# A change to a kernel

A Trainium2 kernel in raw Bass. Each change is traced through the code before it is run; then its result is given, and at the end why.

## The inputs

From the reference program:

~~~python
kernel_name = 'mk_adj_seq_d2_adj_r2_1bf499'
~~~

The reference program's inputs, by name, type and shape:

~~~text
x: float32 [32, 256, 256]
adj: int32 [32, 256, 256]
L0_gnn_Wq: float32 [256, 256]
L0_gnn_Wk: float32 [256, 256]
L0_gnn_Wv: float32 [256, 256]
L0_gnn_Wo: float32 [256, 256]
L0_gnn_bo: float32 [256]
L0_gnn_gamma: float32 [256]
L0_gnn_beta: float32 [256]
L1_gnn_Wq: float32 [256, 256]
L1_gnn_Wk: float32 [256, 256]
L1_gnn_Wv: float32 [256, 256]
L1_gnn_Wo: float32 [256, 256]
L1_gnn_bo: float32 [256]
L1_gnn_gamma: float32 [256]
L1_gnn_beta: float32 [256]
~~~

## The kernel

This version passes the check below.

~~~python
from contextlib import ExitStack
import concourse.bass as bass
from concourse import mybir
F32 = mybir.dt.float32
F32R = mybir.dt.float32r
BF16 = mybir.dt.bfloat16
I32 = mybir.dt.int32
ALU = mybir.AluOpType
ACT = mybir.ActivationFunctionType
P = 128
EPS = 1e-5
MASKED = 2.0 ** 127
LAYERS = 2
FACTORS = ("WqT", "WkT", "WvT", "Wo")
WARM_UP = 5
DMA = 16
class Item:
    def __init__(self, layer, n, b, n2, n4, b4, round, mask):
        self.layer, self.n, self.b = layer, n, b
        self.n2, self.n4, self.b4, self.round = n2, n4, b4, round
        self.mask = mask
def item_order(graphs):
    order = [(0, b) for b in range(5)] + [(1, 0), (1, 1)]
    for b in range(5, graphs - 1):
        order += [(0, b), (1, b - 3)]
    return order[:-1] + [(0, graphs - 1)] + [(1, b) for b in range(graphs - 5, graphs)]
def gnn_two_layers(nc, x, x_t, adj, weights, out):
    B, L, D = x.shape
    LC, DC = L // P, D // P
    assert (LC, DC) == (2, 2)
    ORDER = item_order(B)
    ITEMS = len(ORDER)
    POS = {pair: k for k, pair in enumerate(ORDER)}
    FIRST, BODY = 9, 8
    TURNS = (ITEMS - FIRST - 9) // BODY
    assert all(ORDER[k + BODY * t] == (ORDER[k][0], ORDER[k][1] + BODY // 2 * t)
               for k in range(FIRST - 2, FIRST + BODY + 2) for t in range(TURNS))
    SPARE, SPARE_MASK = (0, B - 5), 4
    DRAIN = 2
    SCALE = -1.0 / float(D) ** 0.5
    ROOT_D = float(D) ** 0.5
    def item(k, turn):
        if not 0 <= k < ITEMS:
            return None
        layer, b = ORDER[k]
        return Item(layer, n=turn * BODY + k, b=turn * (BODY // 2) + b, n2=k % 2, n4=k % 4, b4=b % 4,
                    round=turn + b // 4, mask=SPARE_MASK if b in SPARE and isinstance(turn, int) else b % 4)
    def wait_items(eng, sem, it, lag=0):
        if isinstance(it.n, int) and it.n - lag + 1 <= 0:
            return
        eng.wait_ge(sem, it.n + (1 - lag))
    def run_slots(eng, slot):
        for k in range(FIRST):
            slot(k, 0)
        with eng.Fori(0, TURNS) as turn:
            for k in range(FIRST, FIRST + BODY):
                slot(k, turn)
        for k in range(FIRST + BODY * TURNS, ITEMS + DRAIN):
            slot(k, 0)
    with ExitStack() as ctx:
        def sb(name, shape, dt=F32):
            return ctx.enter_context(nc.sbuf_tensor(name, shape, dt))
        def bank(name):
            return ctx.enter_context(nc.psum_tensor(name, [P, 2, 256], F32))
        def sem(name):
            return ctx.enter_context(nc.semaphore(name))
        ident = sb("ident", [P, P])
        minus_half = sb("minus_half", [P, LC])
        d_eps = sb("d_eps", [P, LC])
        a_hi = [sb(f"a_hi{l}", [P, DC, D], F32R) for l in range(LAYERS)]
        a_lo = [sb(f"a_lo{l}", [P, DC, D], F32R) for l in range(LAYERS)]
        hc_hi = [[sb(f"hc_hi{l}{i}", [P, DC, 2, L], F32R) for i in range(2)] for l in range(LAYERS)]
        hc_lo = [[sb(f"hc_lo{l}{i}", [P, DC, 2, L], F32R) for i in range(2)] for l in range(LAYERS)]
        bo = [sb(f"bo{l}", [P, D]) for l in range(LAYERS)]
        gamma = [sb(f"gamma{l}", [P, D]) for l in range(LAYERS)]
        beta = [sb(f"beta{l}", [P, D]) for l in range(LAYERS)]
        w_in = {(l, w): sb(f"w_{w}{l}", [P, DC, D]) for l in range(LAYERS) for w in FACTORS}
        xt_in = [sb(f"xt_in{i}", [P, DC, L]) for i in range(4)]
        x_in = [sb(f"x_in{i}", [P, LC, D]) for i in range(4)]
        adj_in = [sb(f"adj_in{i}", [P, LC, L], I32) for i in range(4)]
        mask = [sb(f"mask{i}", [P, LC, L], BF16) for i in range(5)]
        x_mid = [sb(f"x_mid{i}", [P, LC, D]) for i in range(4)]
        x_out = sb("x_out", [P, LC, D])
        xt_hi = [sb(f"xt_hi{i}", [P, DC, L], F32R) for i in range(4)]
        xt_lo = [sb(f"xt_lo{i}", [P, DC, L], F32R) for i in range(4)]
        v_hi = [sb(f"v_hi{i}", [P, LC, D], F32R) for i in range(2)]
        v_lo = [sb(f"v_lo{i}", [P, LC, D], F32R) for i in range(2)]
        prob = sb("prob", [P, LC, L])
        pt_hi = sb("pt_hi", [P, LC, L], F32R)
        pt_lo = sb("pt_lo", [P, LC, L], F32R)
        x_bias = [sb(f"x_bias{i}", [P, LC, D]) for i in range(2)]
        y = [sb(f"y{i}", [P, LC, D]) for i in range(2)]
        centred = [sb(f"centred{i}", [P, LC, D]) for i in range(2)]
        normal = [sb(f"normal{i}", [P, LC, D]) for i in range(2)]
        square = [sb(f"square{i}", [P, LC, D]) for i in range(2)]
        neg_max = [sb(f"neg_max{i}", [P, LC]) for i in range(2)]
        row_sum = [sb(f"row_sum{i}", [P, LC]) for i in range(2)]
        row_inv = [sb(f"row_inv{i}", [P, LC]) for i in range(2)]
        y_sum = [sb(f"y_sum{i}", [P, LC]) for i in range(2)]
        neg_mean = [sb(f"neg_mean{i}", [P, LC]) for i in range(2)]
        square_sum = [sb(f"square_sum{i}", [P, LC]) for i in range(2)]
        var_eps = [sb(f"var_eps{i}", [P, LC]) for i in range(2)]
        rstd = [sb(f"rstd{i}", [P, LC]) for i in range(2)]
        ps_xt, ps_h, ps_pt, ps_o, ps_w0, ps_w1 = (
            bank(n) for n in ("ps_xt", "ps_h", "ps_pt", "ps_o", "ps_w0", "ps_w1"))
        ps_sv = ctx.enter_context(nc.psum_tensor("ps_sv", [P, LC, 2, L], F32))
        ps_v = ps_sv[:, :, 1, :]
        ps_w = [ps_w0, ps_w1]
        qk_loaded = [sem(f"qk_loaded{l}") for l in range(LAYERS)]
        vo_loaded = [sem(f"vo_loaded{l}") for l in range(LAYERS)]
        vec_loaded = [sem(f"vec_loaded{l}") for l in range(LAYERS)]
        xt_loaded = [sem(f"xt_loaded{i}") for i in range(4)]
        x_loaded = [sem(f"x_loaded{i}") for i in range(4)]
        adj_loaded = [sem(f"adj_loaded{i}") for i in range(4)]
        stored = sem("stored")
        ident_zero, ident_done, consts_done, gamma_done = (
            sem(n) for n in ("ident_zero", "ident_done", "consts_done", "gamma_done"))
        w_psum, w_hi_done, w_lo_done, c_copied = (
            sem(n) for n in ("w_psum", "w_hi_done", "w_lo_done", "c_copied"))
        h_psum, pt_psum, o_psum = (sem(n) for n in ("h_psum", "pt_psum", "o_psum"))
        sv_psum = [sem(f"sv_psum{c}") for c in range(LC)]
        s_masked = [sem(f"s_masked{c}") for c in range(LC)]
        xt_hi_done, h_hi_done, v_hi_done, pt_hi_done = (
            sem(n) for n in ("xt_hi_done", "h_hi_done", "v_hi_done", "pt_hi_done"))
        xt_lo_done, h_lo_done, v_lo_done, pt_lo_done = (
            sem(n) for n in ("xt_lo_done", "h_lo_done", "v_lo_done", "pt_lo_done"))
        prob_done, inv_done, y_done, mean_done, square_done = (
            sem(n) for n in ("prob_done", "inv_done", "y_done", "mean_done", "square_done"))
        x_bias_done, centred_done, var_done, rstd_done, normal_done = (
            sem(n) for n in ("x_bias_done", "centred_done", "var_done", "rstd_done", "normal_done"))
        mask_done, xt_psum, mid_done, out_done = (sem(n) for n in ("mask_done", "xt_psum", "mid_done", "out_done"))
        last_done = sem("last_done")
        x_rows = x.rearrange("b (c p) d -> b p c d", p=P)
        xt_rows = x_t.rearrange("b (c p) l -> b p c l", p=P)
        adj_rows = adj.rearrange("b (c p) m -> b p c m", p=P)
        out_rows = out.rearrange("b (c p) d -> b p c d", p=P)
        block = ctx.enter_context(nc.Block())
        @block.sync
        def _(sp):
            def load(dst, src, loaded):
                sp.dma_start(dst[:], src).then_inc(loaded, DMA)
            def load_weight(l, w, loaded):
                load(w_in[l, w], weights[l, w].rearrange("(c p) n -> p c n", p=P), loaded[l])
            load_weight(0, "WqT", qk_loaded)
            load_weight(0, "WkT", qk_loaded)
            load(xt_in[0], xt_rows[0], xt_loaded[0])
            load_weight(0, "WvT", vo_loaded)
            load_weight(0, "Wo", vo_loaded)
            load(xt_in[1], xt_rows[1], xt_loaded[1])
            load(adj_in[0], adj_rows[0], adj_loaded[0])
            load(adj_in[1], adj_rows[1], adj_loaded[1])
            load(x_in[0], x_rows[0], x_loaded[0])
            for l in range(LAYERS):
                for tile, name in ((bo, "bo"), (gamma, "gamma"), (beta, "beta")):
                    load(tile[l], weights[l, name].partition_broadcast(P), vec_loaded[l])
                if l == 0:
                    for w in FACTORS:
                        load_weight(1, w, qk_loaded if w in ("WqT", "WkT") else vo_loaded)
                    load(x_in[1], x_rows[1], x_loaded[1])
                    for b in range(2, 4):
                        load(xt_in[b], xt_rows[b], xt_loaded[b])
                        load(adj_in[b], adj_rows[b], adj_loaded[b])
                        load(x_in[b], x_rows[b], x_loaded[b])
            def slot(k, turn):
                old = item(k - 2, turn)
                if old is not None and old.layer == 0 and ORDER[k - 2][1] + 4 < B:
                    wait_items(sp, xt_lo_done, old)
                    load(xt_in[old.b4], xt_rows[old.b + 4], xt_loaded[old.b4])
                    wait_items(sp, x_bias_done, old)
                    load(x_in[old.b4], x_rows[old.b + 4], x_loaded[old.b4])
                    sp.wait_ge(mask_done, old.b + 1)
                    load(adj_in[old.b4], adj_rows[old.b + 4], adj_loaded[old.b4])
                if old is not None and old.layer == 1 and k - 2 < ITEMS - 1:
                    sp.wait_ge(out_done, old.b + 1)
                    sp.dma_start(out_rows[old.b], x_out[:]).then_inc(stored, DMA)
            run_slots(sp, slot)
            sp.wait_ge(stored, DMA * (B - 1))
            for c in range(LC):
                sp.wait_ge(last_done, c + 1)
                sp.dma_start(out_rows[B - 1][:, c, :], x_out[:, c, :]).then_inc(stored, DMA)
            sp.wait_ge(stored, DMA * (B - 1 + LC))
        @block.tensor
        def _(pe):
            def transpose4(dst, src):
                for f in range(2):
                    for r in range(2):
                        last = nc.tensor.transpose(dst[:, f, r * P:(r + 1) * P], src[:, r, f * P:(f + 1) * P],
                                                   ident[:])
                return last
            def product(dst, lhs_hi, lhs_lo, rhs_hi, rhs_lo):
                for r in range(2):
                    rows = slice(r * P, (r + 1) * P)
                    terms = [(h, g, f) for f in range(2)
                             for h, g in ((lhs_lo, rhs_hi), (lhs_hi, rhs_lo), (lhs_hi, rhs_hi))]
                    for i, (h, g, f) in enumerate(terms):
                        last = nc.tensor.matmul(dst[:, r, :], h[:, f, rows], g[:, f, :],
                                                start=(i == 0), stop=(i == len(terms) - 1))
                return last
            def combine_weights(l, i):
                lhs, rhs, loaded = ("WkT", "WqT", qk_loaded) if i == 0 else ("WvT", "Wo", vo_loaded)
                pe.wait_ge(loaded[l], 2 * DMA)
                if l > 0:
                    pe.wait_ge(w_lo_done, 2 * (l - 1) + i + 1)
                for r in range(2):
                    for f in range(2):
                        last = nc.tensor.matmul(ps_w[i][:, r, :], w_in[l, lhs][:, f, r * P:(r + 1) * P],
                                                w_in[l, rhs][:, f, :], start=(f == 0), stop=(f == 1))
                last.then_inc(w_psum, 1)
            pe.wait_ge(ident_done, 1)
            for i in range(WARM_UP):
                nc.tensor.matmul(ps_xt[:, 0, 0:P], ident[:], ident[:], start=True, stop=True)
            combine_weights(0, 0)
            combine_weights(0, 1)
            def project(it, k):
                if k == 0 or k == POS[1, 0]:
                    pe.wait_ge(w_lo_done, 1 if k == 0 else 2 * LAYERS)
                wait_items(pe, xt_lo_done, it)
                wait_items(pe, h_lo_done, it, lag=1)
                product(ps_h, a_hi[it.layer], a_lo[it.layer], xt_hi[it.n4], xt_lo[it.n4]).then_inc(h_psum, 1)
            def scores_and_values(it, k):
                if k == 0:
                    pe.wait_ge(w_lo_done, 2)
                elif k == 1 or k == POS[1, 0]:
                    pe.wait_ge(c_copied, 2 if k == 1 else 2 * LAYERS)
                wait_items(pe, h_lo_done, it)
                wait_items(pe, v_lo_done, it, lag=1)
                xh, xl, hh, hl = xt_hi[it.n4], xt_lo[it.n4], hc_hi[it.layer][it.n2], hc_lo[it.layer][it.n2]
                for c in range(LC):
                    rows = slice(c * P, (c + 1) * P)
                    terms = [(u, w, f) for f in range(DC) for u, w in ((xl, hh), (xh, hl), (xh, hh))]
                    for i, (u, w, f) in enumerate(terms):
                        last = nc.tensor.matmul(ps_sv[:, c, :, :], u[:, f, rows], w[:, f, :, :],
                                                start=(i == 0), stop=(i == len(terms) - 1))
                    last.then_inc(sv_psum[c], 1)
            def slot(k, turn):
                it, before, after, later = (item(k + d, turn) for d in (0, -1, 1, 2))
                if after is not None:
                    project(after, k + 1)
                if k in (1, 2):
                    combine_weights(1, k - 1)
                if before is not None:
                    wait_items(pe, prob_done, before)
                    transpose4(ps_pt, prob).then_inc(pt_psum, 1)
                if later is not None and later.layer == 1:
                    pe.wait_ge(mid_done, later.b + 1)
                    transpose4(ps_xt, x_mid[later.b4]).then_inc(xt_psum, 1)
                if it is not None:
                    scores_and_values(it, k)
                if before is not None:
                    wait_items(pe, pt_lo_done, before)
                    wait_items(pe, v_lo_done, before)
                    wait_items(pe, y_done, before, lag=1)
                    product(ps_o, pt_hi, pt_lo, v_hi[before.n2], v_lo[before.n2]).then_inc(o_psum, 1)
            project(item(0, 0), 0)
            run_slots(pe, slot)
        @block.scalar
        def _(act):
            def split_weights(l):
                act.wait_ge(w_psum, 2 * l + 1)
                nc.scalar.activation(a_hi[l][:], ps_w[0][:], ACT.Copy, scale=SCALE).then_inc(w_hi_done, 1)
                act.wait_ge(w_psum, 2 * l + 2)
                nc.scalar.activation(hc_hi[l][0][:, :, 1, :], ps_w[1][:], ACT.Copy).then_inc(w_hi_done, 1)
            def high_half(it, psum_ready, dst, src, done):
                wait_items(act, psum_ready, it)
                nc.scalar.activation(dst, src, ACT.Copy).then_inc(done, 1)
            def high_half_of_x(it):
                wait_items(act, sv_psum[1], it, lag=4)
                if it.layer == 1:
                    act.wait_ge(xt_psum, it.b + 1)
                    src = ps_xt
                else:
                    act.wait_ge(xt_loaded[it.b4], it.round * DMA + DMA)
                    src = xt_in[it.b4]
                nc.scalar.activation(xt_hi[it.n4][:], src[:], ACT.Copy).then_inc(xt_hi_done, 1)
            def high_half_of_h(it):
                high_half(it, h_psum, hc_hi[it.layer][it.n2][:, :, 0, :], ps_h[:], h_hi_done)
            def slot(k, turn):
                it, before, after, later, old = (item(k + d, turn) for d in (0, -1, 1, 2, -2))
                if later is not None and later.layer == 0:
                    high_half_of_x(later)
                if after is not None:
                    high_half_of_h(after)
                if before is not None:
                    high_half(before, pt_psum, pt_hi[:], ps_pt[:], pt_hi_done)
                if old is not None:
                    wait_items(act, mean_done, old)
                    for c in range(LC):
                        last = nc.scalar.activation(square[old.n2][:, c, :], y[old.n2][:, c, :], ACT.Square,
                                                    bias=neg_mean[old.n2][:, c:c + 1],
                                                    accum_out=square_sum[old.n2][:, c:c + 1])
                    last.then_inc(square_done, 1)
                if later is not None and later.layer == 1:
                    high_half_of_x(later)
                if k == 2:
                    split_weights(1)
                if it is not None:
                    for c in range(LC):
                        wait_items(act, s_masked[c], it)
                        last = nc.scalar.activation(prob[:, c, :], ps_sv[:, c, 0, :], ACT.Exp, scale=-1.0,
                                                    bias=neg_max[it.n2][:, c:c + 1],
                                                    accum_out=row_sum[it.n2][:, c:c + 1])
                    last.then_inc(prob_done, 1)
                    high_half(it, sv_psum[1], v_hi[it.n2][:], ps_v, v_hi_done)
            high_half_of_x(item(0, 0))
            high_half_of_x(item(1, 0))
            split_weights(0)
            high_half_of_h(item(0, 0))
            run_slots(act, slot)
        @block.vector
        def _(dve):
            nc.vector.memset(minus_half[:], -0.5).then_inc(consts_done, 1)
            nc.vector.memset(d_eps[:], D * EPS).then_inc(consts_done, 1)
            def split_weights(l):
                for i, (hi, lo, scale) in enumerate(((a_hi[l][:], a_lo[l][:], SCALE),
                                                     (hc_hi[l][0][:, :, 1, :], hc_lo[l][0][:, :, 1, :], 1.0))):
                    dve.wait_ge(w_hi_done, 2 * l + i + 1)
                    nc.vector.scalar_tensor_tensor(lo, ps_w[i][:], scale, hi.bitcast(F32),
                                                   ALU.mult, ALU.subtract).then_inc(w_lo_done, 1)
            def low_half(it, hi_done, dst, src, hi, done):
                wait_items(dve, hi_done, it)
                nc.vector.tensor_tensor(dst, src, hi.bitcast(F32), ALU.subtract).then_inc(done, 1)
            def low_half_of_h(it):
                low_half(it, h_hi_done, hc_lo[it.layer][it.n2][:, :, 0, :], ps_h[:],
                         hc_hi[it.layer][it.n2][:, :, 0, :], h_lo_done)
            def mask_scores(it, before, c):
                if it is not None:
                    wait_items(dve, sv_psum[c], it)
                    dve.wait_ge(mask_done, it.b + 1)
                if before is not None:
                    last = nc.vector.reciprocal(row_inv[before.n2][:, c:c + 1], row_sum[before.n2][:, c:c + 1])
                    if c == LC - 1:
                        last.then_inc(inv_done, 1)
                if it is not None:
                    nc.vector.tensor_tensor_reduce(out=ps_sv[:, c, 0, :], in0=ps_sv[:, c, 0, :],
                                                   in1=mask[it.mask][:, c, :], scale=1.0, scalar=3.0e38,
                                                   op0=ALU.add, op1=ALU.min,
                                                   accum_out=neg_max[it.n2][:, c:c + 1]).then_inc(s_masked[c], 1)
            def slot(k, turn):
                it, before, after, later, old = (item(k + d, turn) for d in (0, -1, 1, 2, -2))
                if old is not None:
                    wait_items(dve, square_done, old, lag=2)
                    wait_items(dve, inv_done, old)
                    wait_items(dve, o_psum, old)
                    wait_items(dve, x_bias_done, old)
                    for c in range(LC):
                        last = nc.vector.scalar_tensor_tensor(y[old.n2][:, c, :], ps_o[:, c, :],
                                                              row_inv[old.n2][:, c:c + 1], x_bias[old.n2][:, c, :],
                                                              ALU.mult, ALU.add, accum_out=y_sum[old.n2][:, c:c + 1])
                    last.then_inc(y_done, 1)
                    wait_items(dve, y_done, old)
                    nc.vector.tensor_scalar(neg_mean[old.n2][:], y_sum[old.n2][:], -1.0 / D, None,
                                            ALU.mult).then_inc(mean_done, 1)
                if after is not None:
                    low_half_of_h(after)
                if before is not None:
                    low_half(before, pt_hi_done, pt_lo[:], ps_pt[:], pt_hi[:], pt_lo_done)
                mask_scores(it, before, 0)
                if later is not None and later.layer == 1:
                    low_half(later, xt_hi_done, xt_lo[later.n4][:], ps_xt[:], xt_hi[later.n4][:], xt_lo_done)
                mask_scores(it, before, 1)
                if old is not None:
                    wait_items(dve, normal_done, old, lag=2)
                    if k - 2 in (0, POS[1, 0]):
                        dve.wait_ge(gamma_done, ORDER[k - 2][0] + 1)
                    wait_items(dve, mean_done, old)
                    for c in range(LC):
                        last = nc.vector.scalar_tensor_tensor(centred[old.n2][:, c, :], y[old.n2][:, c, :],
                                                              neg_mean[old.n2][:, c:c + 1], gamma[old.layer][:],
                                                              ALU.add, ALU.mult)
                    last.then_inc(centred_done, 1)
                    if k - 2 == ITEMS - 1:
                        wait_items(dve, rstd_done, old)
                        wait_items(dve, centred_done, old)
                        dve.wait_ge(stored, old.b * DMA)
                        for c in range(LC):
                            nc.vector.scalar_tensor_tensor(x_out[:, c, :], centred[old.n2][:, c, :],
                                                           rstd[old.n2][:, c:c + 1], beta[1][:], ALU.mult,
                                                           ALU.add).then_inc(last_done, 1)
                if k == 2:
                    split_weights(1)
                if it is not None:
                    low_half(it, v_hi_done, v_lo[it.n2][:], ps_v, v_hi[it.n2][:], v_lo_done)
                if after is not None and after.layer == 0:
                    make_mask(after)
            def make_mask(it):
                dve.wait_ge(adj_loaded[it.b4], it.round * DMA + DMA)
                nc.vector.tensor_scalar(mask[it.mask][:], adj_in[it.b4][:], 0.0, MASKED, ALU.is_equal,
                                        ALU.mult).then_inc(mask_done, 1)
            split_weights(0)
            low_half_of_h(item(0, 0))
            make_mask(item(0, 0))
            run_slots(dve, slot)
        @block.gpsimd
        def _(pool):
            nc.gpsimd.memset(ident[:], 0.0).then_inc(ident_zero, 1)
            pool.wait_ge(ident_zero, 1)
            nc.gpsimd.affine_select(out=ident[:], in_=ident[:], compare_op=ALU.not_equal, fill=1.0, base=0,
                                    pattern=[[-1, P]], channel_multiplier=1).then_inc(ident_done, 1)
            def scale_gamma(l):
                pool.wait_ge(vec_loaded[l], 3 * DMA)
                nc.gpsimd.tensor_scalar(gamma[l][:], gamma[l][:], ROOT_D, 0.0, ALU.mult,
                                        ALU.add).then_inc(gamma_done, 1)
            def per_row(tile):
                return tile[:].unsqueeze(1).to_broadcast([P, LC, D])
            def low_half_of_x(it):
                wait_items(pool, xt_hi_done, it)
                nc.gpsimd.tensor_tensor(xt_lo[it.n4][:], xt_in[it.b4][:], xt_hi[it.n4][:].bitcast(F32),
                                        ALU.subtract).then_inc(xt_lo_done, 1)
            low_half_of_x(item(0, 0))
            low_half_of_x(item(1, 0))
            def copy_c(l):
                pool.wait_ge(w_lo_done, 2 * l + 2)
                for halves in (hc_hi[l], hc_lo[l]):
                    nc.gpsimd.tensor_copy(halves[1][:, :, 1, :], halves[0][:, :, 1, :].bitcast(F32)).then_inc(c_copied, 1)
            copy_c(0)
            scale_gamma(0)
            pool.wait_ge(consts_done, 2)
            def slot(k, turn):
                it, later, old = item(k, turn), item(k + 2, turn), item(k - 2, turn)
                if later is not None and later.layer == 0:
                    low_half_of_x(later)
                if old is not None:
                    wait_items(pool, square_done, old)
                    nc.gpsimd.tensor_tensor(var_eps[old.n2][:], square_sum[old.n2][:], d_eps[:],
                                            ALU.add).then_inc(var_done, 1)
                    wait_items(pool, var_done, old)
                    nc.gpsimd.tensor_tensor(rstd[old.n2][:], var_eps[old.n2][:], minus_half[:],
                                            ALU.pow).then_inc(rstd_done, 1)
                if it is not None:
                    if it.layer == 0:
                        pool.wait_ge(x_loaded[it.b4], it.round * DMA + DMA)
                    else:
                        pool.wait_ge(mid_done, it.b + 1)
                    wait_items(pool, y_done, it, lag=2)
                    src = x_in[it.b4] if it.layer == 0 else x_mid[it.b4]
                    nc.gpsimd.tensor_tensor(x_bias[it.n2][:], src[:], per_row(bo[it.layer]),
                                            ALU.add).then_inc(x_bias_done, 1)
                if old is not None and k - 2 < ITEMS - 1:
                    z = normal[old.n2]
                    wait_items(pool, rstd_done, old)
                    wait_items(pool, centred_done, old)
                    nc.gpsimd.tensor_tensor(z[:], centred[old.n2][:],
                                            rstd[old.n2][:].unsqueeze(2).to_broadcast([P, LC, D]),
                                            ALU.mult).then_inc(normal_done, 1)
                    wait_items(pool, normal_done, old)
                    if old.layer == 0:
                        if ORDER[k - 2][1] >= 4:
                            pool.wait_ge(xt_psum, old.b - 3)
                        nc.gpsimd.tensor_tensor(x_mid[old.b4][:], z[:], per_row(beta[0]), ALU.add).then_inc(mid_done, 1)
                    else:
                        if not isinstance(old.b, int) or old.b > 0:
                            pool.wait_ge(stored, old.b * DMA)
                        nc.gpsimd.tensor_tensor(x_out[:], z[:], per_row(beta[1]), ALU.add).then_inc(out_done, 1)
                if k == 1:
                    scale_gamma(1)
                if k == 2:
                    copy_c(1)
            run_slots(pool, slot)
_VECTORS = ("bo", "gamma", "beta")
def kernel(**inputs):
    import numpy as _np
    import concourse.bacc as _bacc
    from concourse import mybir as _mybir
    from concourse.bass_utils import run_bass_kernel_spmd as _run
    nc = _bacc.Bacc("TRN2", target_bir_lowering=False, num_devices=1)
    arrays = {}
    def dram_in(name, a):
        a = _np.ascontiguousarray(a)
        arrays[f"in_{name}_dram"] = a
        return nc.dram_tensor(f"in_{name}_dram", a.shape, _mybir.dt.from_np(a.dtype), kind="ExternalInput").ap()
    x, adj = dram_in("x", inputs["x"]), dram_in("adj", inputs["adj"])
    x_t = dram_in("x_t", _np.transpose(inputs["x"], (0, 2, 1)))
    weights = {}
    for l in range(LAYERS):
        for w in FACTORS:
            a = inputs[f"L{l}_gnn_{w[:2]}"]
            weights[l, w] = dram_in(f"L{l}_{w}", _np.transpose(a) if w.endswith("T") else a)
        for w in _VECTORS:
            weights[l, w] = dram_in(f"L{l}_{w}", inputs[f"L{l}_gnn_{w}"])
    out = nc.dram_tensor("out_dram", inputs["x"].shape, _mybir.dt.float32, kind="ExternalOutput").ap()
    gnn_two_layers(nc, x, x_t, adj, weights, out)
    r = _run(nc, [arrays], core_ids=[0])
    return r.results[0]["out_dram"]
~~~

## The check

Each version is built for the chip and then run in the instruction-level simulator with its race detector on. The run must end, and the outputs must be finite and agree with the reference within bounds. A version can fail by a data race, a semaphore race, a deadlock, NaN or inf, wrong values, a read of memory that it has not written, or a refusal by the build. The simulator fills memory that was never written with NaN and refuses most reads of bytes that still belong to an earlier tile. The race detector takes semaphore waits and drains, with what follows from them, as order. Queue order serves between TensorE's matmuls and transposes, except in the row-tile case below; on another engine it does not order a compute instruction's write after an earlier compute instruction's read, whatever the distance. It also counts as data races, when nothing orders them, two engines on one PSUM bank and 32-partition quadrant, reads included; two matmuls from different row tiles of one tiling mode into one bank and quadrant; and two Pool instructions in which different Q7 cores both read or both write the same 16 partitions, the cores being counted from each operand's start partition. A wait on an engine's compute instruction covers its earlier compute instructions. Most reads of SBUF or PSUM bytes last written under another tensor's name are refused, padding included.

## Change 1, to the kernel above

~~~diff
--- before.py
+++ after.py
@@ -101,11 +101,10 @@
         square_sum = [sb(f"square_sum{i}", [P, LC]) for i in range(2)]
         var_eps = [sb(f"var_eps{i}", [P, LC]) for i in range(2)]
         rstd = [sb(f"rstd{i}", [P, LC]) for i in range(2)]
-        ps_xt, ps_h, ps_pt, ps_o, ps_w0, ps_w1 = (
-            bank(n) for n in ("ps_xt", "ps_h", "ps_pt", "ps_o", "ps_w0", "ps_w1"))
-        ps_sv = ctx.enter_context(nc.psum_tensor("ps_sv", [P, LC, 2, L], F32))
-        ps_v = ps_sv[:, :, 1, :]
-        ps_w = [ps_w0, ps_w1]
+        ps_xt, ps_h, ps_pt, ps_o = (bank(n) for n in ("ps_xt", "ps_h", "ps_pt", "ps_o"))
+        ps_sv = [ctx.enter_context(nc.psum_tensor(f"ps_sv{i}", [P, LC, 2, L], F32)) for i in range(2)]
+        ps_w = [[ps_sv[1][:, 0], ps_sv[1][:, 1]], [ps_xt[:], ps_sv[0][:, 0]]]
+        last_out = normal[(ITEMS - 1) % 2]
         qk_loaded = [sem(f"qk_loaded{l}") for l in range(LAYERS)]
         vo_loaded = [sem(f"vo_loaded{l}") for l in range(LAYERS)]
         vec_loaded = [sem(f"vec_loaded{l}") for l in range(LAYERS)]
@@ -115,8 +114,7 @@
         stored = sem("stored")
         ident_zero, ident_done, consts_done, gamma_done = (
             sem(n) for n in ("ident_zero", "ident_done", "consts_done", "gamma_done"))
-        w_psum, w_hi_done, w_lo_done, c_copied = (
-            sem(n) for n in ("w_psum", "w_hi_done", "w_lo_done", "c_copied"))
+        w_psum, w_hi_done, w_lo_done = (sem(n) for n in ("w_psum", "w_hi_done", "w_lo_done"))
         h_psum, pt_psum, o_psum = (sem(n) for n in ("h_psum", "pt_psum", "o_psum"))
         sv_psum = [sem(f"sv_psum{c}") for c in range(LC)]
         s_masked = [sem(f"s_masked{c}") for c in range(LC)]
@@ -134,6 +132,8 @@
         xt_rows = x_t.rearrange("b (c p) l -> b p c l", p=P)
         adj_rows = adj.rearrange("b (c p) m -> b p c m", p=P)
         out_rows = out.rearrange("b (c p) d -> b p c d", p=P)
+        def h_bank(k):
+            return ps_xt if k == 1 else ps_h
         block = ctx.enter_context(nc.Block())
         @block.sync
         def _(sp):
@@ -141,26 +141,37 @@
                 sp.dma_start(dst[:], src).then_inc(loaded, DMA)
             def load_weight(l, w, loaded):
                 load(w_in[l, w], weights[l, w].rearrange("(c p) n -> p c n", p=P), loaded[l])
+            def load_xt(b):
+                load(xt_in[b], xt_rows[b], xt_loaded[b])
+            def load_adj(b):
+                load(adj_in[b], adj_rows[b], adj_loaded[b])
+            def load_x(b):
+                load(x_in[b], x_rows[b], x_loaded[b])
+            def load_vectors(l):
+                for tile, name in ((bo, "bo"), (gamma, "gamma"), (beta, "beta")):
+                    load(tile[l], weights[l, name].partition_broadcast(P), vec_loaded[l])
             load_weight(0, "WqT", qk_loaded)
             load_weight(0, "WkT", qk_loaded)
-            load(xt_in[0], xt_rows[0], xt_loaded[0])
+            load_xt(0)
             load_weight(0, "WvT", vo_loaded)
             load_weight(0, "Wo", vo_loaded)
-            load(xt_in[1], xt_rows[1], xt_loaded[1])
-            load(adj_in[0], adj_rows[0], adj_loaded[0])
-            load(adj_in[1], adj_rows[1], adj_loaded[1])
-            load(x_in[0], x_rows[0], x_loaded[0])
-            for l in range(LAYERS):
-                for tile, name in ((bo, "bo"), (gamma, "gamma"), (beta, "beta")):
-                    load(tile[l], weights[l, name].partition_broadcast(P), vec_loaded[l])
-                if l == 0:
-                    for w in FACTORS:
-                        load_weight(1, w, qk_loaded if w in ("WqT", "WkT") else vo_loaded)
-                    load(x_in[1], x_rows[1], x_loaded[1])
-                    for b in range(2, 4):
-                        load(xt_in[b], xt_rows[b], xt_loaded[b])
-                        load(adj_in[b], adj_rows[b], adj_loaded[b])
-                        load(x_in[b], x_rows[b], x_loaded[b])
+            load_xt(1)
+            load_adj(0)
+            load_xt(2)
+            load_x(0)
+            load_weight(1, "WqT", qk_loaded)
+            load_weight(1, "WkT", qk_loaded)
+            load_vectors(0)
+            load_adj(1)
+            load_xt(3)
+            load_x(1)
+            load_adj(2)
+            load_weight(1, "WvT", vo_loaded)
+            load_weight(1, "Wo", vo_loaded)
+            load_x(2)
+            load_adj(3)
+            load_x(3)
+            load_vectors(1)
             def slot(k, turn):
                 old = item(k - 2, turn)
                 if old is not None and old.layer == 0 and ORDER[k - 2][1] + 4 < B:
@@ -174,10 +185,9 @@
                     sp.wait_ge(out_done, old.b + 1)
                     sp.dma_start(out_rows[old.b], x_out[:]).then_inc(stored, DMA)
             run_slots(sp, slot)
-            sp.wait_ge(stored, DMA * (B - 1))
             for c in range(LC):
                 sp.wait_ge(last_done, c + 1)
-                sp.dma_start(out_rows[B - 1][:, c, :], x_out[:, c, :]).then_inc(stored, DMA)
+                sp.dma_start(out_rows[B - 1][:, c, :], last_out[:, c, :]).then_inc(stored, DMA)
             sp.wait_ge(stored, DMA * (B - 1 + LC))
         @block.tensor
         def _(pe):
@@ -199,11 +209,13 @@
             def combine_weights(l, i):
                 lhs, rhs, loaded = ("WkT", "WqT", qk_loaded) if i == 0 else ("WvT", "Wo", vo_loaded)
                 pe.wait_ge(loaded[l], 2 * DMA)
-                if l > 0:
-                    pe.wait_ge(w_lo_done, 2 * (l - 1) + i + 1)
+                if (l, i) == (1, 0):
+                    pe.wait_ge(h_lo_done, 2)
+                if (l, i) == (1, 1):
+                    pe.wait_ge(v_lo_done, 3)
                 for r in range(2):
                     for f in range(2):
-                        last = nc.tensor.matmul(ps_w[i][:, r, :], w_in[l, lhs][:, f, r * P:(r + 1) * P],
+                        last = nc.tensor.matmul(ps_w[l][i][:, r, :], w_in[l, lhs][:, f, r * P:(r + 1) * P],
                                                 w_in[l, rhs][:, f, :], start=(f == 0), stop=(f == 1))
                 last.then_inc(w_psum, 1)
             pe.wait_ge(ident_done, 1)
@@ -213,35 +225,41 @@
             combine_weights(0, 1)
             def project(it, k):
                 if k == 0 or k == POS[1, 0]:
-                    pe.wait_ge(w_lo_done, 1 if k == 0 else 2 * LAYERS)
+                    pe.wait_ge(w_lo_done, 1 if k == 0 else 4)
                 wait_items(pe, xt_lo_done, it)
                 wait_items(pe, h_lo_done, it, lag=1)
-                product(ps_h, a_hi[it.layer], a_lo[it.layer], xt_hi[it.n4], xt_lo[it.n4]).then_inc(h_psum, 1)
+                product(h_bank(k), a_hi[it.layer], a_lo[it.layer], xt_hi[it.n4], xt_lo[it.n4]).then_inc(h_psum, 1)
             def scores_and_values(it, k):
                 if k == 0:
                     pe.wait_ge(w_lo_done, 2)
-                elif k == 1 or k == POS[1, 0]:
-                    pe.wait_ge(c_copied, 2 if k == 1 else 2 * LAYERS)
+                elif k == 1:
+                    pe.wait_ge(w_lo_done, 3)
+                elif k == 4:
+                    pe.wait_ge(w_lo_done, 6)
                 wait_items(pe, h_lo_done, it)
-                wait_items(pe, v_lo_done, it, lag=1)
+                wait_items(pe, v_lo_done, it, lag=2)
                 xh, xl, hh, hl = xt_hi[it.n4], xt_lo[it.n4], hc_hi[it.layer][it.n2], hc_lo[it.layer][it.n2]
                 for c in range(LC):
                     rows = slice(c * P, (c + 1) * P)
                     terms = [(u, w, f) for f in range(DC) for u, w in ((xl, hh), (xh, hl), (xh, hh))]
                     for i, (u, w, f) in enumerate(terms):
-                        last = nc.tensor.matmul(ps_sv[:, c, :, :], u[:, f, rows], w[:, f, :, :],
+                        last = nc.tensor.matmul(ps_sv[it.n2][:, c, :, :], u[:, f, rows], w[:, f, :, :],
                                                 start=(i == 0), stop=(i == len(terms) - 1))
                     last.then_inc(sv_psum[c], 1)
             def slot(k, turn):
                 it, before, after, later = (item(k + d, turn) for d in (0, -1, 1, 2))
                 if after is not None:
                     project(after, k + 1)
-                if k in (1, 2):
-                    combine_weights(1, k - 1)
+                if k == 1:
+                    combine_weights(1, 0)
                 if before is not None:
                     wait_items(pe, prob_done, before)
                     transpose4(ps_pt, prob).then_inc(pt_psum, 1)
+                if k == 3:
+                    combine_weights(1, 1)
                 if later is not None and later.layer == 1:
+                    if k + 2 == POS[1, 0]:
+                        pe.wait_ge(w_lo_done, 4)
                     pe.wait_ge(mid_done, later.b + 1)
                     transpose4(ps_xt, x_mid[later.b4]).then_inc(xt_psum, 1)
                 if it is not None:
@@ -255,11 +273,16 @@
             run_slots(pe, slot)
         @block.scalar
         def _(act):
-            def split_weights(l):
+            def split_a(l):
                 act.wait_ge(w_psum, 2 * l + 1)
-                nc.scalar.activation(a_hi[l][:], ps_w[0][:], ACT.Copy, scale=SCALE).then_inc(w_hi_done, 1)
+                nc.scalar.activation(a_hi[l][:], ps_w[l][0], ACT.Copy, scale=SCALE).then_inc(w_hi_done, 1)
+            def split_c(l):
                 act.wait_ge(w_psum, 2 * l + 2)
-                nc.scalar.activation(hc_hi[l][0][:, :, 1, :], ps_w[1][:], ACT.Copy).then_inc(w_hi_done, 1)
+                nc.scalar.activation(hc_hi[l][0][:, :, 1, :], ps_w[l][1], ACT.Copy).then_inc(w_hi_done, 1)
+            def copy_c(l):
+                act.wait_ge(w_hi_done, 3 * l + 2)
+                nc.scalar.activation(hc_hi[l][1][:, :, 1, :], hc_hi[l][0][:, :, 1, :].bitcast(F32),
+                                     ACT.Copy).then_inc(w_hi_done, 1)
             def high_half(it, psum_ready, dst, src, done):
                 wait_items(act, psum_ready, it)
                 nc.scalar.activation(dst, src, ACT.Copy).then_inc(done, 1)
@@ -272,14 +295,17 @@
                     act.wait_ge(xt_loaded[it.b4], it.round * DMA + DMA)
                     src = xt_in[it.b4]
                 nc.scalar.activation(xt_hi[it.n4][:], src[:], ACT.Copy).then_inc(xt_hi_done, 1)
-            def high_half_of_h(it):
-                high_half(it, h_psum, hc_hi[it.layer][it.n2][:, :, 0, :], ps_h[:], h_hi_done)
+            def high_half_of_h(it, k):
+                high_half(it, h_psum, hc_hi[it.layer][it.n2][:, :, 0, :], h_bank(k)[:], h_hi_done)
             def slot(k, turn):
                 it, before, after, later, old = (item(k + d, turn) for d in (0, -1, 1, 2, -2))
-                if later is not None and later.layer == 0:
+                if k > 0 and later is not None and later.layer == 0:
                     high_half_of_x(later)
                 if after is not None:
-                    high_half_of_h(after)
+                    high_half_of_h(after, k + 1)
+                if k == 0:
+                    copy_c(0)
+                    high_half_of_x(later)
                 if before is not None:
                     high_half(before, pt_psum, pt_hi[:], ps_pt[:], pt_hi_done)
                 if old is not None:
@@ -292,35 +318,48 @@
                 if later is not None and later.layer == 1:
                     high_half_of_x(later)
                 if k == 2:
-                    split_weights(1)
+                    split_a(1)
+                if k == 3:
+                    split_c(1)
+                    copy_c(1)
                 if it is not None:
                     for c in range(LC):
                         wait_items(act, s_masked[c], it)
-                        last = nc.scalar.activation(prob[:, c, :], ps_sv[:, c, 0, :], ACT.Exp, scale=-1.0,
+                        last = nc.scalar.activation(prob[:, c, :], ps_sv[it.n2][:, c, 0, :], ACT.Exp, scale=-1.0,
                                                     bias=neg_max[it.n2][:, c:c + 1],
                                                     accum_out=row_sum[it.n2][:, c:c + 1])
-                    last.then_inc(prob_done, 1)
-                    high_half(it, sv_psum[1], v_hi[it.n2][:], ps_v, v_hi_done)
+                        if c == LC - 1:
+                            last.then_inc(prob_done, 1)
+                        last = nc.scalar.activation(v_hi[it.n2][:, c, :], ps_sv[it.n2][:, c, 1, :], ACT.Copy)
+                    last.then_inc(v_hi_done, 1)
             high_half_of_x(item(0, 0))
             high_half_of_x(item(1, 0))
-            split_weights(0)
-            high_half_of_h(item(0, 0))
+            split_a(0)
+            split_c(0)
+            high_half_of_h(item(0, 0), 0)
             run_slots(act, slot)
         @block.vector
         def _(dve):
             nc.vector.memset(minus_half[:], -0.5).then_inc(consts_done, 1)
             nc.vector.memset(d_eps[:], D * EPS).then_inc(consts_done, 1)
-            def split_weights(l):
-                for i, (hi, lo, scale) in enumerate(((a_hi[l][:], a_lo[l][:], SCALE),
-                                                     (hc_hi[l][0][:, :, 1, :], hc_lo[l][0][:, :, 1, :], 1.0))):
-                    dve.wait_ge(w_hi_done, 2 * l + i + 1)
-                    nc.vector.scalar_tensor_tensor(lo, ps_w[i][:], scale, hi.bitcast(F32),
-                                                   ALU.mult, ALU.subtract).then_inc(w_lo_done, 1)
+            def split_a(l):
+                dve.wait_ge(w_hi_done, 3 * l + 1)
+                nc.vector.scalar_tensor_tensor(a_lo[l][:], ps_w[l][0], SCALE, a_hi[l][:].bitcast(F32),
+                                               ALU.mult, ALU.subtract).then_inc(w_lo_done, 1)
+            def split_c(l):
+                dve.wait_ge(w_hi_done, 3 * l + 2)
+                nc.vector.tensor_tensor(hc_lo[l][0][:, :, 1, :], ps_w[l][1],
+                                        hc_hi[l][0][:, :, 1, :].bitcast(F32), ALU.subtract).then_inc(w_lo_done, 1)
+            def copy_c(l):
+                dve.wait_ge(w_lo_done, 3 * l + 2)
+                dve.wait_ge(w_hi_done, 3 * l + 3)
+                nc.vector.tensor_copy(hc_lo[l][1][:, :, 1, :],
+                                      hc_lo[l][0][:, :, 1, :].bitcast(F32)).then_inc(w_lo_done, 1)
             def low_half(it, hi_done, dst, src, hi, done):
                 wait_items(dve, hi_done, it)
                 nc.vector.tensor_tensor(dst, src, hi.bitcast(F32), ALU.subtract).then_inc(done, 1)
-            def low_half_of_h(it):
-                low_half(it, h_hi_done, hc_lo[it.layer][it.n2][:, :, 0, :], ps_h[:],
+            def low_half_of_h(it, k):
+                low_half(it, h_hi_done, hc_lo[it.layer][it.n2][:, :, 0, :], h_bank(k)[:],
                          hc_hi[it.layer][it.n2][:, :, 0, :], h_lo_done)
             def mask_scores(it, before, c):
                 if it is not None:
@@ -331,7 +370,7 @@
                     if c == LC - 1:
                         last.then_inc(inv_done, 1)
                 if it is not None:
-                    nc.vector.tensor_tensor_reduce(out=ps_sv[:, c, 0, :], in0=ps_sv[:, c, 0, :],
+                    nc.vector.tensor_tensor_reduce(out=ps_sv[it.n2][:, c, 0, :], in0=ps_sv[it.n2][:, c, 0, :],
                                                    in1=mask[it.mask][:, c, :], scale=1.0, scalar=3.0e38,
                                                    op0=ALU.add, op1=ALU.min,
                                                    accum_out=neg_max[it.n2][:, c:c + 1]).then_inc(s_masked[c], 1)
@@ -351,13 +390,11 @@
                     nc.vector.tensor_scalar(neg_mean[old.n2][:], y_sum[old.n2][:], -1.0 / D, None,
                                             ALU.mult).then_inc(mean_done, 1)
                 if after is not None:
-                    low_half_of_h(after)
+                    low_half_of_h(after, k + 1)
+                if k == 0:
+                    copy_c(0)
                 if before is not None:
                     low_half(before, pt_hi_done, pt_lo[:], ps_pt[:], pt_hi[:], pt_lo_done)
-                mask_scores(it, before, 0)
-                if later is not None and later.layer == 1:
-                    low_half(later, xt_hi_done, xt_lo[later.n4][:], ps_xt[:], xt_hi[later.n4][:], xt_lo_done)
-                mask_scores(it, before, 1)
                 if old is not None:
                     wait_items(dve, normal_done, old, lag=2)
                     if k - 2 in (0, POS[1, 0]):
@@ -371,23 +408,31 @@
                     if k - 2 == ITEMS - 1:
                         wait_items(dve, rstd_done, old)
                         wait_items(dve, centred_done, old)
-                        dve.wait_ge(stored, old.b * DMA)
+                        dve.wait_ge(out_done, old.b - 1)
                         for c in range(LC):
-                            nc.vector.scalar_tensor_tensor(x_out[:, c, :], centred[old.n2][:, c, :],
+                            nc.vector.scalar_tensor_tensor(last_out[:, c, :], centred[old.n2][:, c, :],
                                                            rstd[old.n2][:, c:c + 1], beta[1][:], ALU.mult,
                                                            ALU.add).then_inc(last_done, 1)
+                mask_scores(it, before, 0)
+                if later is not None and later.layer == 1:
+                    low_half(later, xt_hi_done, xt_lo[later.n4][:], ps_xt[:], xt_hi[later.n4][:], xt_lo_done)
+                mask_scores(it, before, 1)
                 if k == 2:
-                    split_weights(1)
+                    split_a(1)
+                if k == 3:
+                    split_c(1)
+                    copy_c(1)
                 if it is not None:
-                    low_half(it, v_hi_done, v_lo[it.n2][:], ps_v, v_hi[it.n2][:], v_lo_done)
+                    low_half(it, v_hi_done, v_lo[it.n2][:], ps_sv[it.n2][:, :, 1, :], v_hi[it.n2][:], v_lo_done)
                 if after is not None and after.layer == 0:
                     make_mask(after)
             def make_mask(it):
                 dve.wait_ge(adj_loaded[it.b4], it.round * DMA + DMA)
                 nc.vector.tensor_scalar(mask[it.mask][:], adj_in[it.b4][:], 0.0, MASKED, ALU.is_equal,
                                         ALU.mult).then_inc(mask_done, 1)
-            split_weights(0)
-            low_half_of_h(item(0, 0))
+            split_a(0)
+            split_c(0)
+            low_half_of_h(item(0, 0), 0)
             make_mask(item(0, 0))
             run_slots(dve, slot)
         @block.gpsimd
@@ -408,11 +453,6 @@
                                         ALU.subtract).then_inc(xt_lo_done, 1)
             low_half_of_x(item(0, 0))
             low_half_of_x(item(1, 0))
-            def copy_c(l):
-                pool.wait_ge(w_lo_done, 2 * l + 2)
-                for halves in (hc_hi[l], hc_lo[l]):
-                    nc.gpsimd.tensor_copy(halves[1][:, :, 1, :], halves[0][:, :, 1, :].bitcast(F32)).then_inc(c_copied, 1)
-            copy_c(0)
             scale_gamma(0)
             pool.wait_ge(consts_done, 2)
             def slot(k, turn):
@@ -426,15 +466,6 @@
                     wait_items(pool, var_done, old)
                     nc.gpsimd.tensor_tensor(rstd[old.n2][:], var_eps[old.n2][:], minus_half[:],
                                             ALU.pow).then_inc(rstd_done, 1)
-                if it is not None:
-                    if it.layer == 0:
-                        pool.wait_ge(x_loaded[it.b4], it.round * DMA + DMA)
-                    else:
-                        pool.wait_ge(mid_done, it.b + 1)
-                    wait_items(pool, y_done, it, lag=2)
-                    src = x_in[it.b4] if it.layer == 0 else x_mid[it.b4]
-                    nc.gpsimd.tensor_tensor(x_bias[it.n2][:], src[:], per_row(bo[it.layer]),
-                                            ALU.add).then_inc(x_bias_done, 1)
                 if old is not None and k - 2 < ITEMS - 1:
                     z = normal[old.n2]
                     wait_items(pool, rstd_done, old)
@@ -451,10 +482,17 @@
                         if not isinstance(old.b, int) or old.b > 0:
                             pool.wait_ge(stored, old.b * DMA)
                         nc.gpsimd.tensor_tensor(x_out[:], z[:], per_row(beta[1]), ALU.add).then_inc(out_done, 1)
+                if it is not None:
+                    if it.layer == 0:
+                        pool.wait_ge(x_loaded[it.b4], it.round * DMA + DMA)
+                    else:
+                        pool.wait_ge(mid_done, it.b + 1)
+                    wait_items(pool, y_done, it, lag=2)
+                    src = x_in[it.b4] if it.layer == 0 else x_mid[it.b4]
+                    nc.gpsimd.tensor_tensor(x_bias[it.n2][:], src[:], per_row(bo[it.layer]),
+                                            ALU.add).then_inc(x_bias_done, 1)
                 if k == 1:
                     scale_gamma(1)
-                if k == 2:
-                    copy_c(1)
             run_slots(pool, slot)
 _VECTORS = ("bo", "gamma", "beta")
 def kernel(**inputs):
~~~

### Trace

1. The hunks in order.
 - PSUM: `ps_w0`, `ps_w1` go; `ps_sv` becomes two tensors. `ps_w` aliases `ps_sv[1]`, `ps_xt` and `ps_sv[0][:, 0]`. `last_out` aliases a `normal` tile.
 - `c_copied` goes; `w_hi_done` and `w_lo_done` now count 3 per layer.
 - `h_bank(1)` is `ps_xt`.
 - SP: load order changes; the final stores read `last_out` without the `stored` wait.
 - PE: new waits in `combine_weights`; `combine_weights(1,1)` moves to slot 3; `v_lo_done` lag becomes 2.
 - ACT: weight splits separated, `copy_c` added, v copied per chunk, item 2's x half moved in slot 0.
 - DVE: the same splits, `copy_c`, and the centred block ahead of the scores.
 - Pool: `copy_c` removed, `x_bias` moved last.

2. Space. `ps_xt`, `ps_h`, `ps_pt`, `ps_o` take 4 × 2 KiB. Each `ps_sv[i]` is 2·2·256·4 = 4096 bytes, two banks. The total is 8 banks, exactly PSUM. Each `ps_sv[i][:, c]` is one bank, so a matmul into it with 512 columns stays inside. SBUF does not grow.

3. Order of items: k=0..4 is (0,0)..(0,4), then 5 is (1,0), 6 is (1,1), 7 is (0,5), 8 is (1,2). `POS[1, 0]` is 5.

4. `ps_sv[1]` holds layer 0's weights first. Could item 1's scores overwrite them early? At k=1 PE waits `w_lo_done` 3. DVE's third increment is `copy_c(0)`, after both splits, and each waited on ACT's `w_hi_done`. Item 0 writes `ps_sv[0]`, which nothing has touched. Its c half is covered by `w_lo_done` 2. While ACT splits bank 0, PE fills bank 1, a different bank.

5. `ps_xt` in its new roles. Warm-up matmuls are TensorE's own. Slot 0 writes item 1's h there. ACT reads it after `h_psum` 2 and DVE after `h_hi_done` 2, giving `h_lo_done` 2. Slot 1's `combine_weights(1, 0)` has `pe.wait_ge(h_lo_done, 2)`, so both readers are finished. ACT's `split_a(1)` waits `w_psum` 3, and DVE's waits `w_hi_done` 4 and makes `w_lo_done` 4. Slot 3's transpose for item 5 waits `w_lo_done` 4. Every handover has its wait. `ps_h` skips item 1: item 2 waits `h_lo_done` 2, later than item 0's reads.

6. `ps_sv[0][:, 0]` for layer 1's c. Slot 3 waits `v_lo_done` 3, so item 2's mask, exp, v_hi and v_lo reads are done. ACT reads at `w_psum` 4, DVE at `w_hi_done` 5. Item 4 next writes `ps_sv[0]` with `w_lo_done` 6. Item 3 uses `ps_sv[1]` and does not meet it. Item 5's `hc[1][1]` c half is the copy behind `w_lo_done` 6, which `copy_c` makes after `w_hi_done` 6.

7. Double buffer in general. Scores(n) wait `v_lo_done` n-1, that is item n-2 on the same tensor; v_lo(n-2) follows `v_hi_done`, which follows both exps. n=2 waits 1; in the loop the value is 8·turn+k-1. Did lag 1 protect anything else? `prob`: exp(n) waits `s_masked`, hence `sv_psum`, after transpose(n-1) in slot n. `v_hi[n2]`: the c=0 copy follows `s_masked[0]`, hence `sv_psum[0]` of n, after product(n-2) in slot n-1. `neg_max[n2]` is rewritten after `sv_psum` of n, after `prob_done` of n-2. These hold.

8. ACT's per-chunk v copy reads bank c only after DVE's `s_masked[c]`. DVE may then be in the item's bank 1, in `ps_xt` or, in slot 3, in `ps_sv[0][:, 0]`, not in the item's bank 0. `v_hi_done` sits on the second copy and covers the first. `prob_done` sits on exp c=1 and covers exp c=0. The reciprocal still follows `low_half(before, pt_hi_done…)`, so `row_sum` is ready.

9. Deadlock over the start. ACT slot 0: h of item 1, `copy_c(0)`, x of item 2; PE's project(1) needs only `xt_lo_done` 2 and `h_lo_done` 1. DVE slot 2 blocks in `split_a(1)` on ACT slot 2, which needs PE slot 1. PE slot 3 needs `v_lo_done` 3 and `mid_done` 1, from DVE and Pool slot 2. DVE slot 3's `split_c(1)` needs ACT slot 3, which needs x of item 5 from PE slot 3, already past `combine_weights(1, 1)`. No cycle is formed. All start loads are issued without a wait, so their new order cannot block.

10. Centred before the scores: it waits `normal_done` of item k-4 (Pool slot k-2), `mean_done` and `gamma_done`; none need this slot's scores. Its read of `y` is separated from the next write of that tile by DVE's own `y_done` wait a slot later.

11. Pool's `x_bias` last. Slot 5's `x_bias` for (1,0) reads `x_mid[0]`; slot 6 writes `x_mid[0]` for (0,4). Is the write after the read still ordered, since `normal_done` of slot 5 now comes before the read? In slot 6 Pool first waits on its own `var_done`, then `normal_done`, increments made by instructions issued after the read. That wait covers earlier Pool instructions. The PE transpose is covered by `xt_psum` 1. In the loop the distance is greater.

12. `xt_lo_done` has two incrementing engines. Item 7 on Pool follows ACT's xt_hi(7), after exp(4) c=1, after DVE's `s_masked[1]`, issued behind xt_lo(6). Item 8 on DVE follows PE's project(7) through `xt_psum`. The order mask 0, x, mask 1 is kept, so the increments remain ordered.

13. The tail. `last_out` is `normal[1]`, last written and read for item ITEMS-3, which is (1,B-3). Its addition makes `out_done` B-2, exactly `old.b - 1`. Pool makes no `normal` for the last item. Could the last stores meet Pool's `stored` wait of (B-2)·16? They follow `last_done`, hence `rstd_done` of the last item, which Pool issues after that wait. The final wait 16·(B+1) is the sum of B-1 and 2 stores, so no partial mix satisfies it.

14. Operands: `split_c` on DVE has one PSUM input. Both copies write F32R from SBUF data already split, so values agree. Pool touches no PSUM. `ps_sv[1][:, 0]` is a partial index, like `adj_rows[b]`; a refusal there is not visible.

15. Weighing: no fault was found. The riskiest new access is layer 1's weights in `ps_xt` and `ps_sv[0]`, closed by `pe.wait_ge(h_lo_done, 2)`, `pe.wait_ge(v_lo_done, 3)` and the `w_lo_done` waits of 4 and 6. The forecast is a pass.

Verdict before the run: it passes the check (chance of passing: 88 in 100).

### Result

The version passed the check.

## Why change 1 passed

A near version failed with a data race:

~~~text
PsumBankConflict: PSUM bank conflict (core 0): DVE READ(ps_sv0) and the earlier Activation READ(ps_sv0) both use PSUM bank 5, partitions 0-31, and nothing orders them: the earlier instruction is Activation instruction #10 and engine DVE is only synchronized with Activation instructions through #7.
Prior Instruction I-1968 : ACT Activation wait:S[sv_psum1]>=1 out=[dt.float32r@v_hi0_set:[[512, 128], [1, 512]]] in=[dt.float32@ps_sv0_set+256:[[1024, 128], [512, 2], [1, 256]], 0, 1, 0] func=ActivationFunctionType.Copy  update:S[v_hi_done]++1
[cut]
~~~

From that version to this one (the hunks that bear on the fault; 6 others are left out):

~~~diff
--- before.py
+++ after.py
@@ -317,19 +321,20 @@
                     split_a(1)
                 if k == 3:
-                    split_c(1, 0)
-                    split_c(1, 1)
+                    split_c(1)
+                    copy_c(1)
                 if it is not None:
                     for c in range(LC):
-                        if c == LC - 1:
-                            high_half(it, sv_psum[1], v_hi[it.n2][:], ps_sv[it.n2][:, :, 1, :], v_hi_done)
                         wait_items(act, s_masked[c], it)
                         last = nc.scalar.activation(prob[:, c, :], ps_sv[it.n2][:, c, 0, :], ACT.Exp, scale=-1.0,
                                                     bias=neg_max[it.n2][:, c:c + 1],
                                                     accum_out=row_sum[it.n2][:, c:c + 1])
-                    last.then_inc(prob_done, 1)
+                        if c == LC - 1:
+                            last.then_inc(prob_done, 1)
+                        last = nc.scalar.activation(v_hi[it.n2][:, c, :], ps_sv[it.n2][:, c, 1, :], ACT.Copy)
+                    last.then_inc(v_hi_done, 1)
             high_half_of_x(item(0, 0))
             high_half_of_x(item(1, 0))
             split_a(0)
-            split_c(0, 0)
+            split_c(0)
             high_half_of_h(item(0, 0), 0)
             run_slots(act, slot)
~~~

The riskiest access is ACT's v copy. It reads the same PSUM bank as the scores of its chunk, which DVE masks in place.

`ps_xt`, `ps_h`, `ps_pt` and `ps_o` take banks 0 to 3, so chunks 0 and 1 of `ps_sv[0]` lie in banks 4 and 5.

The near version issued one copy of both chunks before `wait_items(act, s_masked[c], it)` for c = 1. For chunk 1 it had waited only for `sv_psum[1]`, as the message's `wait:S[sv_psum1]>=1` shows. DVE's `tensor_tensor_reduce` on chunk 1 waits for the same increment, so nothing ordered the two. The DVE instruction is cut from the message. It is likely that mask: counting ACT instructions from one, #7 is the second c split, DVE's last ACT wait before item 0's masks, and #10 is the v copy.

In this version, `nc.scalar.activation(v_hi[it.n2][:, c, :], ps_sv[it.n2][:, c, 1, :], ACT.Copy)` follows that chunk's `s_masked[c]` wait. DVE has then left the bank, and returns for v only after `v_hi_done`, which the second copy raises.

The rule, that two engines conflict on one bank and 32-partition quadrant even when both read, is stated by the check and the message. The Trainium skill's PSUM page agrees, and gives it as a hardware error on trn2.

The trace in hindsight. The forecast was right. Step 8 decided it: the v copy reads "bank c only after DVE's `s_masked[c]`", and `v_hi_done` on the second copy covers the first. That is the order whose absence the near version's run reports.

The recounts agree: 8 banks; `w_lo_done` 3, 4 and 6; `v_lo_done` 3 for items 0 to 2; `out_done` B-2 for the last tile.

Step 14 left open whether the build takes the partial index `ps_sv[1][:, 0]`; the pass settles that for the build. It settles nothing about the chip.

To carry over. When two engines share a PSUM tile whose chunks are banks, check that each read of a bank is ordered after the other engine's last access to that bank, directly or through what the matmul's engine had waited for, not just after the matmul, even where the columns differ or both only read.
